# A change to a kernel

A Trainium2 kernel in Tile for eight cores. Each change is traced through the code before it is run; then its result is given, and at the end why.

## The inputs

From the reference program:

~~~python
kernel_name = 'mk_recurrent_d1_jaxref_r8_9f6400'
~~~

The reference program's inputs, by name, type and shape, before any split over the cores:

~~~text
L0_attn_x: bfloat16 [8, 256, 256]
L0_attn_w_dq: bfloat16 [192, 256]
L0_attn_w_uq: bfloat16 [256, 192]
L0_attn_w_dkv: bfloat16 [64, 256]
L0_attn_w_uk: bfloat16 [256, 64]
L0_attn_w_uv: bfloat16 [256, 64]
L0_attn_w_qr: bfloat16 [1024, 192]
L0_attn_w_kr: bfloat16 [1024, 256]
L0_attn_w_out: bfloat16 [256, 256]
L0_ffn_Wq: bfloat16 [256, 256]
L0_ffn_Wk: bfloat16 [256, 256]
L0_ffn_Wv: bfloat16 [256, 256]
L0_ffn_Wo: bfloat16 [256, 256]
L0_ffn_w_ln1: bfloat16 [256]
L0_ffn_w_ln2: bfloat16 [256]
L0_ffn_Wr: bfloat16 [8, 256]
L0_ffn_Wg: bfloat16 [8, 512, 256]
L0_ffn_Wu: bfloat16 [8, 512, 256]
L0_ffn_Wd: bfloat16 [8, 256, 512]
~~~

## The kernel

This version passes the check below.

~~~python
import ml_dtypes
import numpy as np
from concourse import mybir
import concourse.bass as bass
FP = mybir.dt.float32
BF = mybir.dt.bfloat16
AF = mybir.ActivationFunctionType
OP = mybir.AluOpType
N_WARM = 7
R_LO, R_HI = 2.0 ** -60, 2.0 ** 60
C = 112
def input_shard_spec():
    return {"L0_attn_x": (("core_a", "core_b", "hbm"), None, None)}
def _rope_tables():
    t = np.arange(256, dtype=np.float32)
    inv = (1.0 / 10000.0 ** (np.arange(0, 64, 2, dtype=np.float32) / 64)).astype(np.float32)
    f = t[:, None] * inv[None, :]
    c = np.concatenate([np.cos(f)] * 2, axis=-1)
    s = np.concatenate([-np.sin(f), np.sin(f)], axis=-1)
    tab = np.stack([c, s], axis=1)
    return np.ascontiguousarray(tab.reshape(2, 128, 2, 64).transpose(1, 0, 2, 3).reshape(128, 256)).astype(ml_dtypes.bfloat16)
def kernel(tc, ins, outs):
    nc = tc.nc
    tab_d = nc.inline_tensor(_rope_tables(), name="rope_tab")
    id_d = nc.inline_tensor(np.eye(128).astype(ml_dtypes.bfloat16), name="ident_tab")
    cst_d = nc.inline_tensor(np.concatenate([np.triu(np.ones((128, 128)), 1), np.tile(np.where(np.arange(1, 3 * C + 1) <= 256, np.arange(1, 3 * C + 1), -1), (128, 1))], 1).astype(ml_dtypes.bfloat16), name="cst_tab")
    with tc.sbuf_pool(name="w", bufs=1) as wp, tc.sbuf_pool(name="a", bufs=1) as ap, tc.psum_pool(name="ps", bufs=1) as pp:
        with tc.manual_schedule():
            _body(tc, nc, ins, outs[0], wp, ap, pp, tab_d, id_d, cst_d)
def _body(tc, nc, ins, out, wp, ap, pp, tab_d, id_d, cst_d):
    V, S, G, T, SY = nc.vector, nc.scalar, nc.gpsimd, nc.tensor, nc.sync
    def bank(name, tag="bank", bufs=6):
        return pp.tile([128, 512], FP, name=name, tag=tag, bufs=bufs)
    def bbank(name):
        return pp.tile([128, 1024], BF, name=name, tag="bank", bufs=6)
    x_sb = ap.tile([128, 2, 256], BF, name="x_sb")
    SY.dma_start(out=x_sb[:], in_=ins["L0_attn_x"][0].rearrange("(c p) e -> p c e", p=128))
    def nat(eng, name, src, c, p=128):
        t = wp.tile([p, c, src.shape[1]], BF, name=name)
        eng.dma_start(out=t[:], in_=src.rearrange("(c p) e -> p c e", p=p))
        return t
    wq_n = nat(S, "wq_n", ins["L0_ffn_Wq"], 2)
    ident = wp.tile([128, 128], BF, name="ident")
    SY.dma_start(out=ident[:], in_=id_d[:])
    wk_n = nat(SY, "wk_n", ins["L0_ffn_Wk"], 2)
    wv_n = nat(SY, "wv_n", ins["L0_ffn_Wv"], 2)
    wkrT = wp.tile([128, 2, 1024], BF, name="wkrT")
    SY.dma_start_transpose(out=wkrT[:], in_=ins["L0_attn_w_kr"][:, :])
    S.preload_act_table(AF.Sqrt)
    wln = wp.tile([128, 2, 2], BF, name="wln")
    with nc.allow_non_contiguous_dma(reason="tiny"):
        G.dma_start(out=wln[:, 0, :], in_=ins["L0_ffn_w_ln1"].rearrange("(c p) -> p c", p=128))
    wukv_n = wp.tile([128, 2, 2, 128], BF, name="wukv_n")
    wuq_n = wp.tile([128, 2, 256], BF, name="wuq_n")
    G.memset(wukv_n[:, :, :, 0:64], 0.0)
    G.memset(wuq_n[:, :, 64:128], 0.0)
    G.dma_start(out=wukv_n[:, 0, :, 64:128], in_=ins["L0_attn_w_uk"].rearrange("(c p) e -> p c e", p=128))
    G.dma_start(out=wukv_n[:, 1, :, 64:128], in_=ins["L0_attn_w_uv"].rearrange("(c p) e -> p c e", p=128))
    G.dma_start(out=wuq_n[:, :, 0:64], in_=ins["L0_attn_w_uq"][:, 0:64].rearrange("(c p) e -> p c e", p=128))
    G.dma_start(out=wuq_n[:, :, 128:256], in_=ins["L0_attn_w_uq"][:, 64:192].rearrange("(c p) e -> p c e", p=128))
    wo_n = nat(G, "wo_n", ins["L0_ffn_Wo"], 2)
    cst = wp.tile([128, 128 + 3 * C], BF, name="cst")
    G.dma_start(out=cst[:], in_=cst_d[:])
    upper, iota = cst[:, 0:128], cst[:, 128:128 + 3 * C]
    wlnb = wp.tile([128, 256], BF, name="wlnb")
    G.dma_start(out=wlnb[:], in_=ins["L0_ffn_w_ln2"].rearrange("(a e) -> a e", a=1).to_broadcast([128, 256]))
    wr_n = wp.tile([8, 256], BF, name="wr_n")
    G.dma_start(out=wr_n[:], in_=ins["L0_ffn_Wr"][:, :])
    wout_n = nat(G, "wout_n", ins["L0_attn_w_out"], 2)
    wqrA = wp.tile([128, 1, 1024], BF, name="wqrA")
    wqrB = wp.tile([128, 1, 1024], BF, name="wqrB")
    wgp, wup, wdp = [], [], []
    def moe_w(ep, parts="gud"):
        if "g" in parts:
            g_ = wp.tile([128, 2, 1024], BF, name=f"wg{ep}")
            SY.dma_start_transpose(out=g_[:], in_=ins["L0_ffn_Wg"][2 * ep:2 * ep + 2].rearrange("e i h -> (e i) h"))
            wgp.append(g_)
        if "u" in parts:
            u_ = wp.tile([128, 2, 1024], BF, name=f"wu{ep}")
            SY.dma_start_transpose(out=u_[:], in_=ins["L0_ffn_Wu"][2 * ep:2 * ep + 2].rearrange("e i h -> (e i) h"))
            wup.append(u_)
        if "d" in parts:
            d_ = wp.tile([128, 4, 512], BF, name=f"wd{ep}")
            SY.dma_start_transpose(out=d_[:], in_=ins["L0_ffn_Wd"][2 * ep:2 * ep + 2].rearrange("e h i -> (e h) i"))
            wdp.append(d_)
    moe_w(0)
    SY.dma_start_transpose(out=wqrA[:], in_=ins["L0_attn_w_qr"][:, 0:128])
    SY.dma_start_transpose(out=wqrB[:], in_=ins["L0_attn_w_qr"][:, 64:192])
    moe_w(1)
    wsrc = wp.tile([128, 512], BF, name="wsrc")
    V.memset(wsrc[:].bitcast(FP), 0.0)
    ones = wp.tile([128, 128], BF, name="ones")
    V.memset(ones[:], 1.0)
    nhalf = wp.tile([128, 4], FP, name="nhalf")
    V.memset(nhalf[:], -0.5)
    wqP = wp.tile([128, 2, 16, 32], BF, name="wqP")
    wkP = wp.tile([128, 2, 16, 32], BF, name="wkP")
    qtok = ap.tile([128, 2, 16, 128], BF, name="qtok")
    ktok = ap.tile([128, 2, 16, 128], BF, name="ktok")
    v2 = ap.tile([128, 2, 16, 17], BF, name="v2")
    v1 = ap.tile([128, 2, 16, 17], BF, name="v1")
    for t_ in (wqP, wkP):
        V.memset(t_[:, :, :, 16:32].bitcast(FP).rearrange("p a b c -> p (a b) c"), 0.0)
    for t_ in (v2, v1):
        V.memset(t_[:, :, :, 16:17], 1.0)
    for t_ in (ktok, qtok):
        G.memset(t_[:, :, :, 80:128].bitcast(FP).rearrange("p a b c -> p (a b) c"), 0.0)
    def warm(n, w=512):
        for _ in range(n):
            p = bank("warm")
            T.matmul(p[:, 0:w], lhsT=wsrc[:, 0:128], rhs=wsrc[:, 0:w], start=True, stop=True)
    def fill(n, w=512):
        ps = bank("fill", tag="acc", bufs=1)
        for _ in range(n):
            T.matmul(ps[:, 0:w], lhsT=wsrc[:, 0:128], rhs=wsrc[:, 0:w], start=True, stop=True, skip_group_check=True)
    warm(N_WARM)
    def cp(eng, o, i_):
        if eng is S:
            S.copy(o, i_)
        else:
            eng.tensor_copy(o, i_)
    def wtrans(dst, src, c, p, eng, name, pad=False):
        ps = bbank(name)
        m = c * p
        for kt in range(2):
            for j in range(c):
                T.transpose(ps[:, kt * m + j * p:kt * m + (j + 1) * p], src[:, j, kt * 128:(kt + 1) * 128], ident[0:p, 0:p])
        if pad:
            cp(eng, dst[:, :, :, 0:16].rearrange("p k h d -> p (k h) d"), ps[:, 0:2 * m].rearrange("p (h d) -> p h d", d=16))
        else:
            cp(eng, dst[:].rearrange("p k m -> p (k m)"), ps[:, 0:2 * m])
    st = ap.tile([128, 2, 6], FP, name="st")
    mv = ap.tile([128, 2, 2], FP, name="mv")
    for tt in range(2):
        V.bn_stats(st[:, tt, :], x_sb[:, tt, :])
    for tt in range(2):
        V.bn_aggr(mv[:, tt, :], st[:, tt, :])
    ve = ap.tile([128, 4], FP, name="ve")
    V.tensor_scalar(ve[:, 2:4], mv[:, :, 1], 1.0 + 1e-5, 1e-10, op0=OP.mult, op1=OP.add)
    V.tensor_scalar(ve[:, 0:2], mv[:, :, 1], 1e-5, None, op0=OP.add)
    rs = ap.tile([128, 4], FP, name="rs")
    S.activation(rs[:], ve[:], AF.Sqrt)
    S.preload_act_table(AF.Exp)
    tab = wp.tile([128, 2, 2, 64], BF, name="tab")
    S.dma_start(out=tab[:].rearrange("p a b c -> p (a b c)"), in_=tab_d[:])
    wd_n = wp.tile([128, 2, 256], BF, name="wd_n")
    S.dma_start(out=wd_n[0:64, 0, :], in_=ins["L0_attn_w_dq"][0:64, :])
    S.dma_start(out=wd_n[64:128, 0, :], in_=ins["L0_attn_w_dkv"][:, :])
    S.dma_start(out=wd_n[:, 1, :], in_=ins["L0_attn_w_dq"][64:192, :])
    V.reciprocal(rs[:], rs[:])
    rstd, rr = rs[:, 0:2], rs[:, 2:4]
    xn = ap.tile([128, 2, 256], FP, name="xn")
    xnb = ap.tile([128, 2, 256], BF, name="xnb")
    xn1 = ap.tile([128, 2, 256], BF, name="xn1")
    xnT = ap.tile([128, 2, 256], BF, name="xnT")
    xn1T = ap.tile([128, 2, 256], BF, name="xn1T")
    for tt in range(2):
        V.tensor_scalar(xn1[:, tt, :], x_sb[:, tt, :], mv[:, tt, 0:1], rr[:, tt:tt + 1], op0=OP.subtract, op1=OP.mult)
    wvT = wp.tile([128, 2, 256], BF, name="wvT")
    wtrans(wqP, wq_n, 2, 128, V, "tq", pad=True)
    wtrans(wkP, wk_n, 2, 128, V, "tk", pad=True)
    def transpose_tok(dst, src, wcol, name):
        ps = [bbank(name)]
        ps.append(bbank(name) if wcol is not None else ps[0])
        o = [0, 0 if wcol is not None else 256]
        for kt in range(2):
            for tt in range(2):
                T.transpose(ps[kt][:, o[kt] + tt * 128:o[kt] + (tt + 1) * 128], src[:, tt, kt * 128:(kt + 1) * 128], ident[:])
        if wcol is not None:
            V.tensor_scalar(dst[:, 0, :], ps[0][:, 0:256], wcol[:, 0:1], None, op0=OP.mult)
            S.activation(dst[:, 1, :], ps[1][:, 0:256], AF.Copy, scale=wcol[:, 1:2])
        else:
            V.tensor_copy(dst[:].rearrange("p a b -> p (a b)"), ps[0][:, 0:512])
    wlf = wp.tile([128, 2, 2], FP, name="wlf")
    V.tensor_copy(wlf[:, 0, :], wln[:, 0, :])
    transpose_tok(xn1T, xn1, wlf[:, 0, :], "tx1")
    qk2T = ap.tile([128, 4, 512], BF, name="qk2T")
    def qk2(b, eng):
        p = bank("qk")
        pk = bank("qk") if eng is None else p
        for (w_, o) in ((wqP, 0), (wkP, 256)):
            d_ = pk if o else p
            for kt in range(2):
                lh = w_[:, kt, 4 * b:4 * b + 4, :].rearrange("p s c -> p (s c)")
                T.matmul(d_[:, o:o + 256], lhsT=lh, rhs=xn1T[:, kt, :], start=(kt == 0 and (o == 0 or eng is None)), stop=(kt == 1), skip_group_check=True)
        if eng is None:
            S.copy(qk2T[:, b, 0:256], p[:, 0:256])
            V.tensor_copy(qk2T[:, b, 256:512], pk[:, 256:512])
        else:
            cp(eng, qk2T[:, b, :], p[:])
    def make_v(dst, lhs_fn, nk, rhs_fn, name, eng):
        p = bank(name)
        for tt in range(2):
            for kt in range(nk):
                T.matmul(p[:, tt * 256:(tt + 1) * 256], lhsT=lhs_fn(kt, tt), rhs=rhs_fn(kt), start=(kt == 0 and tt == 0), stop=(kt == nk - 1), skip_group_check=True)
        cp(eng, dst[:, :, :, 0:16].rearrange("p t h d -> p (t h) d"), p[:].rearrange("p (h d) -> p h d", d=16))
    rall = ap.tile([128, 4, 16], FP, name="rall")
    def attention(kf, qf, vt, scale, o_sb, name, tags, lag, gs):
        pts = {}
        state = {}
        def av(h):
            if h % 8 == 0:
                state["acc"] = bank(f"{name}acc", tag=tags[h // 8], bufs=1)
            acc = state["acc"]
            pT, hh = pts[h]
            c = (h % 8) * 17
            T.matmul(acc[:, c:c + 17], lhsT=pT[:, hh, 0:128], rhs=vt[:, 0, h, :], start=True, stop=True)
            T.matmul(acc[:, 136 + c:136 + c + 17], lhsT=pT[:, hh, 128:256], rhs=vt[:, 0, h, :], start=True, stop=False)
            T.matmul(acc[:, 136 + c:136 + c + 17], lhsT=pT[:, hh, 256:384], rhs=vt[:, 1, h, :], start=False, stop=True)
            if h % 8 == 7:
                g = h // 8
                a4 = acc[:, 0:272].rearrange("p (t h d) -> p t h d", t=2, d=17)
                rec = rall[:, (0 if name == "f" else 2) + g, :].rearrange("p (t h) -> p t h", t=2)
                V.reciprocal(rec, a4[:, :, :, 16])
                V.tensor_tensor(o_sb[:, :, g * 128:(g + 1) * 128].rearrange("p t (h d) -> p t h d", d=16), a4[:, :, :, 0:16],
                                rec.unsqueeze(3).to_broadcast([128, 2, 8, 16]), op=OP.mult)
        ng = 16 // gs
        def scores(g, parts=None):
            for js in (parts or (range(gs),)):
                sc = {j: bank(f"{name}sc") for j in js}
                for j in js:
                    T.matmul(sc[j][:, 0:256], lhsT=kf(gs * g + j, 0), rhs=qf(gs * g + j, 0, 256), start=True, stop=True)
                for j in js:
                    T.matmul(sc[j][:, 256:384], lhsT=kf(gs * g + j, 1), rhs=qf(gs * g + j, 128, 256), start=True, stop=True)
                for j in js:
                    if j % 2 == 0:
                        pT = ap.tile([128, 2, 384], BF, name=f"{name}pT", tag="pT", bufs=8)
                    S.activation(pT[:, j % 2, :], sc[j][:, 0:384], AF.Exp, scale=scale)
                    pts[gs * g + j] = (pT, j % 2)
                    if j % 2 == 1:
                        dg = pT[:].rearrange("p h (b q) -> p h b q", b=3)[:, :, 0:3:2, :]
                        G.affine_select(dg, dg, pattern=[[0, 2], [0, 2], [1, 128]], compare_op=OP.is_ge, fill=0.0, base=0, channel_multiplier=-1)
        def values(g):
            for j in range(gs):
                av(gs * g + j)
        def steps():
            for g in range(ng + lag):
                if g < ng:
                    scores(g)
                if g >= lag:
                    values(g - lag)
                yield
        return scores, values, steps()
    def out_proj1(o_sb, name):
        oT = ap.tile([128, 2, 2, 128], BF, name=f"{name}oT")
        for tt in range(2):
            pt = bbank(f"{name}ot")
            for kt in range(2):
                T.transpose(pt[:, kt * 128:(kt + 1) * 128], o_sb[:, tt, kt * 128:(kt + 1) * 128], ident[:])
            cp(V if name == "f" else S, oT[:, tt].rearrange("p a b -> p (a b)"), pt[:, 0:256])
        return oT
    def out_proj2(oT, wT, name):
        prs = []
        for tt in range(2):
            pr = bank(f"{name}pr")
            for kt in range(2):
                T.matmul(pr[:, 0:256], lhsT=oT[:, tt, kt, :], rhs=wT[:, kt, :], start=(kt == 0), stop=(kt == 1))
            prs.append(pr)
        return prs
    wdT = wp.tile([128, 2, 256], BF, name="wdT")
    wukvT = wp.tile([128, 2, 256], BF, name="wukvT")
    wuqT = wp.tile([128, 2, 256], BF, name="wuqT")
    woutT = wp.tile([128, 2, 256], BF, name="woutT")
    woT = wp.tile([128, 2, 256], BF, name="woT")
    cA = ap.tile([128, 256], BF, name="cA")
    cB = ap.tile([128, 256], BF, name="cB")
    qT = ap.tile([128, 16, 256], BF, name="qT")
    kT = ap.tile([128, 16, 256], BF, name="kT")
    def lat(d_, a, eng):
        p = bank("pc")
        for kt in range(2):
            T.matmul(p[:, 0:256], lhsT=wdT[:, kt, a:a + 128], rhs=xnT[:, kt, :], start=(kt == 0), stop=(kt == 1))
        cp(eng, d_[:], p[:, 0:256])
    def b_kv(eng):
        p = bbank("pwu")
        for kv in range(2):
            for c in range(2):
                T.transpose(p[:, kv * 256 + c * 128:kv * 256 + (c + 1) * 128], wukv_n[:, kv, c, :], ident[:])
        cp(eng, wukvT[:].rearrange("p a b -> p (a b)"), p[:, 0:512])
    def b_q(eng):
        p = bbank("pwq")
        for ab in range(2):
            for c in range(2):
                T.transpose(p[:, ab * 256 + c * 128:ab * 256 + (c + 1) * 128], wuq_n[:, c, ab * 128:(ab + 1) * 128], ident[:])
        cp(eng, wuqT[:].rearrange("p a b -> p (a b)"), p[:, 0:512])
    def tok_step(isq, tt):
        tok, tT = (qtok, qT) if isq else (ktok, kT)
        ts = slice(tt * 128, (tt + 1) * 128)
        raw = ap.tile([128, 16, 64], BF, name="raw", bufs=3)
        rot = ap.tile([128, 16, 64], BF, name="rot", bufs=3)
        def mm(hf):
            p = bank("pq")
            cs = slice(hf * 512, (hf + 1) * 512)
            if isq:
                T.matmul(p[:], lhsT=cA[:, ts], rhs=wqrA[:, 0, cs], start=True, stop=False)
                T.matmul(p[:], lhsT=cB[:, ts], rhs=wqrB[:, 0, cs], start=False, stop=True)
            else:
                for kt in range(2):
                    T.matmul(p[:], lhsT=xnT[:, kt, ts], rhs=wkrT[:, kt, cs], start=(kt == 0), stop=(kt == 1))
            cp(S, raw[:, hf * 8:(hf + 1) * 8, :].rearrange("p a b -> p (a b)"), p[:])
        def content(eng=V):
            p = bank("pcn")
            if isq:
                T.matmul(p[:, 0:256], lhsT=cA[:, ts], rhs=wuqT[:, 0, :], start=True, stop=False)
                T.matmul(p[:, 0:256], lhsT=cB[:, ts], rhs=wuqT[:, 1, :], start=False, stop=True)
            else:
                T.matmul(p[:, 0:256], lhsT=cA[:, ts], rhs=wukvT[:, 0, :], start=True, stop=True)
            cp(eng, tok[:, tt, :, 64:80], p[:, 0:256].rearrange("p (h d) -> p h d", d=16))
        def rotate(e0=G, e1=V):
            for hf, eng in ((0, e0), (1, e1)):
                sb = tab[:, tt, 1, hf * 32:hf * 32 + 32].unsqueeze(1).to_broadcast([128, 16, 32])
                eng.tensor_tensor(rot[:, :, hf * 32:hf * 32 + 32], raw[:, :, 32 - hf * 32:64 - hf * 32], sb, op=OP.mult)
        def cosm(eng=V):
            cosb = tab[:, tt, 0, :].unsqueeze(1).to_broadcast([128, 16, 64])
            eng.tensor_tensor(tok[:, tt, :, 0:64], raw[:], cosb, op=OP.mult)
        def late(eng=V):
            eng.tensor_tensor(tok[:, tt, :, 0:64], tok[:, tt, :, 0:64], rot[:], op=OP.add)
            SY.dma_start_transpose(out=tT[:, :, ts], in_=tok[:, tt].rearrange("p h c -> p (h c)"))
        return mm, content, rotate, cosm, late
    o2_sb = ap.tile([128, 2, 256], BF, name="o2_sb")
    o1_sb = ap.tile([128, 2, 256], BF, name="o1_sb")
    P_, A_, _ = attention(
        lambda h, kb: qk2T[32 * (h % 4):32 * (h % 4) + 16, h // 4, 256 + kb * 128:256 + (kb + 1) * 128],
        lambda h, a, b: qk2T[32 * (h % 4):32 * (h % 4) + 16, h // 4, a:b],
        v2, 0.25, o2_sb, "f", ("acc", "y"), 1, 4)
    _, _, att1 = attention(
        lambda h, kb: kT[0:80, h, kb * 128:(kb + 1) * 128],
        lambda h, a, b: qT[0:80, h, a:b],
        v1, float(1.0 / np.sqrt(80.0)), o1_sb, "m", ("acc", "acc"), 3, 2)
    def run(gen, n):
        for _ in range(n):
            next(gen, None)
    k0 = tok_step(False, 0)
    k1 = tok_step(False, 1)
    q0 = tok_step(True, 0)
    q1 = tok_step(True, 1)
    halves = (range(0, 2), range(2, 4))
    qk2(0, None)
    qk2(1, V)
    P_(0)
    qk2(2, V)
    for tt in range(2):
        V.tensor_scalar(xnb[:, tt, :], x_sb[:, tt, :], mv[:, tt, 0:1], rstd[:, tt:tt + 1], op0=OP.subtract, op1=OP.mult)
    wtrans(wvT, wv_n, 2, 128, V, "tv")
    P_(1, halves)
    transpose_tok(xnT, xnb, None, "tx")
    P_(2, halves[:1])
    qk2(3, V)
    make_v(v2, lambda kt, tt: xn1T[:, kt, tt * 128:(tt + 1) * 128], 2, lambda kt: wvT[:, kt, :], "v2p", V)
    P_(2, halves[1:])
    P_(3, halves)
    for tt in range(2):
        V.tensor_scalar(xn[:, tt, :], x_sb[:, tt, :], mv[:, tt, 0:1], rstd[:, tt:tt + 1], op0=OP.subtract, op1=OP.mult)
    A_(0)
    wtrans(wdT, wd_n, 2, 128, V, "td")
    A_(1)
    b_kv(V)
    lat(cA, 0, V)
    A_(2)
    A_(3)
    wtrans(woT, wo_n, 2, 128, V, "two")
    lat(cB, 128, S)
    G.memset(wqrA[64:128, 0, :], 0.0)
    x2 = ap.tile([128, 2, 256], FP, name="x2")
    sq = ap.tile([128, 2, 256], BF, name="sq")
    ss = ap.tile([128, 2], FP, name="ss")
    oTf = out_proj1(o2_sb, "f")
    b_q(V)
    prs = out_proj2(oTf, woT, "f")
    for tt in range(2):
        V.tensor_tensor(x2[:, tt, :], prs[tt][:, 0:256], xn[:, tt, :], op=OP.add)
    wrT = wp.tile([128, 2, 8], BF, name="wrT")
    S.activation(sq[:, 0, :], x2[:, 0, :], AF.Square, scale=1.0 / 16, accum_out=ss[:, 0:1])
    k0[0](0)
    k0[0](1)
    k1[0](0)
    k1[0](1)
    V.scalar_tensor_tensor(sq[:, 1, :], in0=x2[:, 1, :], scalar=1.0 / 256, in1=x2[:, 1, :], op0=OP.mult, op1=OP.mult, accum_out=ss[:, 1:2])
    r2 = ap.tile([128, 2], FP, name="r2")
    x2w = ap.tile([128, 2, 256], FP, name="x2w")
    G.tensor_scalar(ss[:], ss[:], 1e-5, None, op0=OP.add)
    G.tensor_tensor(r2[:], ss[:], nhalf[:, 0:2], op=OP.pow)
    V.tensor_tensor(x2w[:], x2[:], wlnb[:].unsqueeze(1).to_broadcast([128, 2, 256]), op=OP.mult)
    pw = bbank("pw")
    for kt in range(2):
        T.transpose(pw[:, kt * 8:kt * 8 + 8], wr_n[:, kt * 128:(kt + 1) * 128], ident[0:8, 0:8])
    V.tensor_copy(wrT[:].rearrange("p a b -> p (a b)"), pw[:, 0:16])
    k0[1]()
    fill(2)
    xn2 = ap.tile([128, 2, 256], BF, name="xn2")
    xn2T = ap.tile([128, 2, 256], BF, name="xn2T")
    V.tensor_scalar(xn2[:, 0, :], x2w[:, 0, :], r2[:, 0:1], None, op0=OP.mult)
    S.activation(xn2[:, 1, :], x2w[:, 1, :], AF.Copy, scale=r2[:, 1:2])
    k0[2]()
    q0[0](0)
    q0[0](1)
    k0[3]()
    transpose_tok(xn2T, xn2, None, "tx2")
    moe_w(2, "gu")
    q0[2](G, G)
    k1[1]()
    fill(1)
    def logits():
        pl = bank("pl")
        for tt in range(2):
            for kt in range(2):
                T.matmul(pl[:, tt * 8:tt * 8 + 8], lhsT=xn2T[:, kt, tt * 128:(tt + 1) * 128], rhs=wrT[:, kt, :], start=(kt == 0 and tt == 0), stop=(kt == 1), skip_group_check=True)
        return pl
    pl = logits()
    cw = ap.tile([128, 2, 8], BF, name="cw")
    posm = ap.tile([128, 2, 8], FP, name="posm")
    cnt = ap.tile([128, 8], FP, name="cnt")
    ovi = ap.tile([1, 1], mybir.dt.int32, name="ovi")
    def route_a(pl, mid=None):
        top = ap.tile([128, 2, 8], FP, name="top")
        lg = pl[:, 0:16].rearrange("p (a b) -> p a b", a=2)
        for tt in range(2):
            V.max(top[:, tt, :], lg[:, tt, :])
        mk = ap.tile([128, 2, 8], BF, name="mk")
        V.tensor_tensor(mk[:], lg, top[:, :, 1:2].to_broadcast([128, 2, 8]), op=OP.is_ge)
        df = ap.tile([128, 2, 8], FP, name="df")
        V.tensor_tensor(df[:], lg, top[:, :, 0:1].to_broadcast([128, 2, 8]), op=OP.subtract)
        ex = ap.tile([128, 2, 8], FP, name="ex")
        S.activation(ex[:], df[:], AF.Exp)
        if mid is not None:
            mid()
        po = bank("po")
        T.matmul(po[:, 0:16], lhsT=upper, rhs=mk[:].rearrange("p a b -> p (a b)"), start=True, stop=False, skip_group_check=True)
        T.matmul(po[:, 8:16], lhsT=ones[:], rhs=mk[:, 0, :], start=False, stop=True, skip_group_check=True)
        T.matmul(po[:, 16:24], lhsT=ones[:], rhs=mk[:, 0, :], start=False, stop=False, skip_group_check=True)
        T.matmul(po[:, 16:24], lhsT=ones[:], rhs=mk[:, 1, :], start=False, stop=True, skip_group_check=True)
        V.scalar_tensor_tensor(posm[:].rearrange("p a b -> p (a b)"), in0=po[:, 0:16], scalar=1.0, in1=mk[:].rearrange("p a b -> p (a b)"),
                               op0=OP.add, op1=OP.mult)
        return ex, mk, po
    def route_b(ex, mk, po):
        cu = ap.tile([128, 2, 8], FP, name="cu")
        den = ap.tile([128, 2], FP, name="den")
        for tt in range(2):
            V.scalar_tensor_tensor(cu[:, tt, :], in0=ex[:, tt, :], scalar=1.0, in1=mk[:, tt, :], op0=OP.mult, op1=OP.mult, accum_out=den[:, tt:tt + 1])
        V.reciprocal(den[:], den[:])
        V.scalar_tensor_tensor(cw[:], in0=cu[:], scalar=0.5, in1=den[:].unsqueeze(2).to_broadcast([128, 2, 8]), op0=OP.mult, op1=OP.mult)
        V.tensor_scalar(cnt[:], po[:, 16:24], float(C), None, op0=OP.is_gt)
    y_box = {}
    Ps, PT, wc, xg, ams, yEs = {}, {}, {}, {}, {}, {}
    def sel_p(e, off=0, eng=V):
        Ps[e] = ap.tile([128, 2, C], BF, name="Ps", bufs=3)
        for tt in range(2):
            eng.tensor_scalar(Ps[e][:, tt, :], iota[:, off:off + C], posm[:, tt, e:e + 1], None, op0=OP.is_equal)
    def gather(e, eng):
        p = bank("xgp")
        for hb in range(2):
            for tt in range(2):
                T.matmul(p[:, hb * C:(hb + 1) * C], lhsT=xn2[:, tt, hb * 128:(hb + 1) * 128], rhs=Ps[e][:, tt, :], start=(tt == 0), stop=(tt == 1))
        xg[e] = ap.tile([128, 2, C], BF, name="xg", bufs=3)
        cp(eng, xg[e][:].rearrange("p a b -> p (a b)"), p[:, 0:2 * C])
    def trans_p(e, eng):
        p = bank("pwt")
        pb = p[:].bitcast(BF)
        for tt in range(2):
            T.transpose(pb[0:C, tt * 128:(tt + 1) * 128], Ps[e][:, tt, :], ident[:])
        for tt in range(2):
            T.matmul(p[0:C, 256:257], lhsT=Ps[e][:, tt, :], rhs=cw[:, tt, e:e + 1], start=(tt == 0), stop=(tt == 1), skip_group_check=True)
        PT[e] = ap.tile([C, 2, 128], BF, name="PT", bufs=4)
        wc[e] = ap.tile([C, 1], FP, name="wc", bufs=4)
        cp(eng, PT[e][:].rearrange("p a b -> p (a b)"), pb[0:C, 0:256])
        V.tensor_copy(wc[e][:], p[0:C, 256:257])
    def hidden(e, hu_act=True, mid=None):
        def mm(w_, nm):
            p = bank(nm)
            for ib in range(4):
                i0 = (e % 2) * 512 + ib * 128
                for kt in range(2):
                    T.matmul(p[:, ib * C:(ib + 1) * C], lhsT=w_[e // 2][:, kt, i0:i0 + 128], rhs=xg[e][:, kt, :], start=(kt == 0), stop=(kt == 1))
            return p
        hg = mm(wgp, "hg")
        th = ap.tile([128, 4 * C], BF, name="th", bufs=3)
        S.activation(th[:], hg[:, 0:4 * C], AF.Tanh, scale=0.5)
        if mid is not None:
            mid()
        hu = mm(wup, "hu")
        gh = ap.tile([128, 4 * C], BF, name="gh", bufs=3)
        V.scalar_tensor_tensor(gh[:], in0=th[:], scalar=1.0, in1=hg[:, 0:4 * C], op0=OP.add, op1=OP.mult)
        am = ap.tile([128, 4 * C], BF, name="am", bufs=3)
        ams[e] = am
        if hu_act:
            hb = ap.tile([128, 4 * C], BF, name="hb", bufs=3)
            S.copy(hb[:], hu[:, 0:4 * C])
            return lambda: V.tensor_tensor(am[:], gh[:], hb[:], op=OP.mult)
        return lambda: V.tensor_tensor(am[:], gh[:], hu[:, 0:4 * C], op=OP.mult)
    def down(e, eng):
        p = bank("yE")
        for ib in range(4):
            T.matmul(p[0:C, 0:256], lhsT=ams[e][:, ib * C:(ib + 1) * C], rhs=wdp[e // 2][:, ib, (e % 2) * 256:(e % 2) * 256 + 256], start=(ib == 0), stop=(ib == 3))
        yEs[e] = ap.tile([C, 256], BF, name="yEs", bufs=3)
        if eng is S:
            S.activation(yEs[e][:], p[0:C, 0:256], AF.Copy, scale=wc[e][:])
        else:
            V.tensor_scalar(yEs[e][:], p[0:C, 0:256], wc[e][:], None, op0=OP.mult)
    def scatter(e, first=False, last=False):
        if "y" not in y_box:
            y_box["y"] = pp.tile([128, 2, 256], FP, name="y", tag="y", bufs=1)
        y = y_box["y"]
        for tt in range(2):
            T.matmul(y[:, tt, :], lhsT=PT[e][:, tt, :], rhs=yEs[e][:], start=(first and tt == 0), stop=last, skip_group_check=True)
    def plain_pass(off, first=False):
        sel_p(0, off)
        gather(0, S)
        trans_p(0, S)
        sel_p(1, off)
        for e in range(8):
            am_op = hidden(e)
            if e < 7:
                gather(e + 1, S)
                trans_p(e + 1, S)
            am_op()
            if e >= 1:
                down(e - 1, S)
                scatter(e - 1, first=first and e == 1, last=True)
            if e < 6:
                sel_p(e + 2, off)
        down(7, S)
        scatter(7, last=True)
    s_sb = ap.tile([128, 2, 256], BF, name="s_sb")
    rt = route_a(pl, lambda: q1[0](0))
    sel_p(0)
    gather(0, S)
    k0[4]()
    q0[1](S)
    k1[2]()
    sel_p(1)
    k1[3]()
    route_b(*rt)
    k1[4]()
    q0[3]()
    sel_p(2)
    q0[4]()
    att = lambda n=1: run(att1, n)
    for e in range(8):
        am_op = hidden(e, e < 4 or e == 7, att if 5 <= e < 7 else None)
        if e == 0:
            q1[0](1)
            q1[1](S)
            q1[2](G, G)
        if e < 4:
            am_op()
        if e == 2:
            make_v(v1, lambda kt, tt: cA[:, tt * 128:(tt + 1) * 128], 1, lambda kt: wukvT[:, 1, :], "v1p", V)
        if e == 3:
            wtrans(woutT, wout_n, 2, 128, V, "tout")
        if e == 0:
            trans_p(0, S)
        if e + 1 < 8:
            gather(e + 1, S if e < 4 else V)
            trans_p(e + 1, S if e < 4 else V)
        if e >= 4:
            am_op()
        if 4 <= e < 7:
            att()
        if e >= 1:
            down(e - 1, S if e < 5 or e == 7 else V)
        if e >= 2:
            scatter(e - 2, first=(e == 2))
        if 0 < e < 6:
            sel_p(e + 2, eng=G if e < 4 else V)
        if e == 0:
            q1[3]()
        if e == 1:
            q1[4]()
            moe_w(2, "d")
            moe_w(3)
        if 4 <= e < 7:
            att(2)
        if e == 2:
            ovf = ap.tile([1, 1], FP, name="ovf")
            V.tensor_reduce(ovf[:], cnt[0:1, :], axis=mybir.AxisListType.X, op=OP.add)
            V.tensor_copy(ovi[:], ovf[:])
        if e == 5:
            over = nc.values_load(ovi[0:1, 0:1], min_val=0, max_val=8, skip_runtime_bounds_check_because="a count of at most 8 experts")
    every0 = ap.tile([128, 8, 258], BF, name="every0")
    every1 = ap.tile([128, 8, 256], BF, name="every1")
    res0 = ap.tile([128, 258], BF, name="res0")
    res1 = ap.tile([128, 256], BF, name="res1")
    def range_flag():
        ok = ap.tile([128, 64], FP, name="okr")
        okc = ap.tile([128, 1], FP, name="okc")
        rf = rall[:].rearrange("p a b -> p (a b)")
        V.tensor_scalar(ok[:], rf, R_LO, None, op0=OP.is_ge)
        V.scalar_tensor_tensor(ok[:], in0=rf, scalar=R_HI, in1=ok[:], op0=OP.is_le, op1=OP.mult, accum_out=okc[:])
        badc = ap.tile([128, 1], BF, name="badc")
        V.tensor_scalar(badc[:], okc[:], -1.0, 64.0, op0=OP.mult, op1=OP.add)
        pf = bank("pf")
        T.matmul(pf[:, 0:1], lhsT=ones[:], rhs=badc[:], start=True, stop=True)
        V.tensor_copy(res0[:, 256:258], pf[:, 0:1].to_broadcast([128, 2]))
    def finish():
        y = y_box["y"]
        pairs = ((res0, every0), (res1, every1))
        for tt in range(2):
            o2 = ap.tile([128, 256], FP, name=f"o2{tt}")
            V.tensor_tensor(o2[:], y[:, tt, :], x2[:, tt, :], op=OP.add)
            th = ap.tile([128, 256], BF, name=f"fth{tt}")
            S.activation(th[:], o2[:], AF.Tanh, scale=0.5)
            os_ = ap.tile([128, 256], BF, name=f"os{tt}")
            V.tensor_tensor(os_[:], o2[:], s_sb[:, tt, :], op=OP.mult)
            gs = ap.tile([128, 256], BF, name=f"gs{tt}")
            V.scalar_tensor_tensor(gs[:], in0=th[:], scalar=1.0, in1=os_[:], op0=OP.add, op1=OP.mult)
            V.tensor_tensor(pairs[tt][0][:, 0:256], gs[:], x_sb[:, tt, :], op=OP.add)
        with tc.collective(replica_groups=[list(range(8))], shared_outs=[every0[:], every1[:]], sems=2) as cc:
            for (res, every), sem in zip(pairs, cc.sems):
                cc.remote_dma_broadcast_einops(every[:], res[:], remote_sem=sem, repeat="R p f -> S p R f")
            for tt, ((res, every), sem) in enumerate(zip(pairs, cc.sems)):
                cc.wait_inc(sem, 16, acquire=[every[:]])
                SY.dma_start(out=out[:, tt * 128:(tt + 1) * 128, :].rearrange("b p e -> p b e"), in_=every[:, :, 0:256])
    oTm = out_proj1(o1_sb, "m")
    scatter(6)
    down(7, S)
    range_flag()
    prs1 = out_proj2(oTm, woutT, "m")
    scatter(7, last=True)
    for tt in range(2):
        S.activation(s_sb[:, tt, :], prs1[tt][:, 0:256], AF.Copy, scale=0.5)
    with tc.If(over != 0, preferred_fallthrough_block=False):
        plain_pass(C)
        plain_pass(2 * C)
    finish()
    anyf = ap.tile([1, 1], FP, name="anyf")
    V.tensor_reduce(anyf[:], every0[0:1, :, 256], axis=mybir.AxisListType.X, op=OP.max)
    anyi = ap.tile([1, 1], mybir.dt.int32, name="anyi")
    V.tensor_copy(anyi[:], anyf[:])
    flag = nc.values_load(anyi[0:1, 0:1], min_val=0, max_val=8192, skip_runtime_bounds_check_because="a count of at most 8192 elements")
    def safe_attention(kf, qf, vt, scale, o_sb):
        for h in range(16):
            for tt in range(2):
                nk = 128 * (tt + 1)
                sc = bank("zsc")
                T.matmul(sc[:, 0:nk], lhsT=qf(h, tt * 128, tt * 128 + 128), rhs=kf(h, nk), start=True, stop=True)
                sf = ap.tile([128, 256], FP, name="zsf", bufs=2)
                S.activation(sf[:, 0:nk], sc[:, 0:nk], AF.Copy, scale=scale)
                dg = sf[:, tt * 128:nk]
                G.affine_select(dg, dg, pattern=[[-1, 128]], compare_op=OP.is_ge, fill=-3.0e38, base=0, channel_multiplier=1)
                mx = ap.tile([128, 1], FP, name="zmx", bufs=2)
                V.tensor_reduce(mx[:], sf[:, 0:nk], axis=mybir.AxisListType.X, op=OP.max)
                V.tensor_scalar(sf[:, 0:nk], sf[:, 0:nk], mx[:], None, op0=OP.subtract)
                pb = ap.tile([128, 256], BF, name="zpb", bufs=2)
                S.activation(pb[:, 0:nk], sf[:, 0:nk], AF.Exp)
                pt = bbank("zpt")
                for kb in range(tt + 1):
                    T.transpose(pt[:, kb * 128:(kb + 1) * 128], pb[:, kb * 128:(kb + 1) * 128], ident[:])
                pts = ap.tile([128, 256], BF, name="zps", bufs=2)
                V.tensor_copy(pts[:, 0:nk], pt[:, 0:nk])
                ac = bank("zac")
                for kb in range(tt + 1):
                    T.matmul(ac[:, 0:17], lhsT=pts[:, kb * 128:(kb + 1) * 128], rhs=vt[:, kb, h, :], start=(kb == 0), stop=(kb == tt))
                rc = ap.tile([128, 1], FP, name="zrc", bufs=2)
                V.reciprocal(rc[:], ac[:, 16:17])
                V.tensor_scalar(o_sb[:, tt, h * 16:(h + 1) * 16], ac[:, 0:16], rc[:], None, op0=OP.mult)
    with tc.If(flag != 0, preferred_fallthrough_block=False):
        safe_attention(
            lambda h, n: qk2T[32 * (h % 4):32 * (h % 4) + 16, h // 4, 256:256 + n],
            lambda h, a, b: qk2T[32 * (h % 4):32 * (h % 4) + 16, h // 4, a:b], v2, 0.25, o2_sb)
        safe_attention(lambda h, n: kT[0:80, h, 0:n], lambda h, a, b: qT[0:80, h, a:b], v1, float(1.0 / np.sqrt(80.0)), o1_sb)
        prs1 = out_proj2(out_proj1(o1_sb, "m"), woutT, "m")
        for tt in range(2):
            S.activation(s_sb[:, tt, :], prs1[tt][:, 0:256], AF.Copy, scale=0.5)
        prs = out_proj2(out_proj1(o2_sb, "f"), woT, "f")
        for tt in range(2):
            V.tensor_tensor(x2[:, tt, :], prs[tt][:, 0:256], xn[:, tt, :], op=OP.add)
            V.scalar_tensor_tensor(sq[:, tt, :], in0=x2[:, tt, :], scalar=1.0 / 256, in1=x2[:, tt, :], op0=OP.mult, op1=OP.mult, accum_out=ss[:, tt:tt + 1])
        G.tensor_scalar(ss[:], ss[:], 1e-5, None, op0=OP.add)
        G.tensor_tensor(r2[:], ss[:], nhalf[:, 0:2], op=OP.pow)
        V.tensor_tensor(x2w[:], x2[:], wlnb[:].unsqueeze(1).to_broadcast([128, 2, 256]), op=OP.mult)
        for tt in range(2):
            V.tensor_scalar(xn2[:, tt, :], x2w[:, tt, :], r2[:, tt:tt + 1], None, op0=OP.mult)
        transpose_tok(xn2T, xn2, None, "tx2")
        route_b(*route_a(logits()))
        y_box.clear()
        plain_pass(0, True)
        plain_pass(C)
        plain_pass(2 * C)
        finish()
~~~

## The check

Each version is built for the chip and then run in the instruction-level simulator with its race detector on. The run must end, and the outputs must be finite and agree with the reference within bounds. A version can fail by a data race, a semaphore race, a deadlock, NaN or inf, wrong values, a read of memory that it has not written, or a refusal by the build. The simulator fills memory that was never written with NaN and refuses most reads of bytes that still belong to an earlier tile. Tile gives a tile its slot at its first write; tiles of one tag take their slots in the order in which the code first writes them, while other ready work may be reordered; a deadlock over slots is found when the kernel is built.

## Change 1, to the kernel above

~~~diff
--- before.py
+++ after.py
@@ -58,6 +58,10 @@
     G.dma_start(out=wukv_n[:, 1, :, 64:128], in_=ins["L0_attn_w_uv"].rearrange("(c p) e -> p c e", p=128))
     G.dma_start(out=wuq_n[:, :, 0:64], in_=ins["L0_attn_w_uq"][:, 0:64].rearrange("(c p) e -> p c e", p=128))
     G.dma_start(out=wuq_n[:, :, 128:256], in_=ins["L0_attn_w_uq"][:, 64:192].rearrange("(c p) e -> p c e", p=128))
+    wd_n = wp.tile([128, 2, 256], BF, name="wd_n")
+    G.dma_start(out=wd_n[0:64, 0, :], in_=ins["L0_attn_w_dq"][0:64, :])
+    G.dma_start(out=wd_n[64:128, 0, :], in_=ins["L0_attn_w_dkv"][:, :])
+    G.dma_start(out=wd_n[:, 1, :], in_=ins["L0_attn_w_dq"][64:192, :])
     wo_n = nat(G, "wo_n", ins["L0_ffn_Wo"], 2)
     cst = wp.tile([128, 128 + 3 * C], BF, name="cst")
     G.dma_start(out=cst[:], in_=cst_d[:])
@@ -67,6 +71,8 @@
     wr_n = wp.tile([8, 256], BF, name="wr_n")
     G.dma_start(out=wr_n[:], in_=ins["L0_ffn_Wr"][:, :])
     wout_n = nat(G, "wout_n", ins["L0_attn_w_out"], 2)
+    tab = wp.tile([128, 2, 2, 64], BF, name="tab")
+    G.dma_start(out=tab[:].rearrange("p a b c -> p (a b c)"), in_=tab_d[:])
     wqrA = wp.tile([128, 1, 1024], BF, name="wqrA")
     wqrB = wp.tile([128, 1, 1024], BF, name="wqrB")
     wgp, wup, wdp = [], [], []
@@ -103,8 +109,6 @@
         V.memset(t_[:, :, :, 16:32].bitcast(FP).rearrange("p a b c -> p (a b) c"), 0.0)
     for t_ in (v2, v1):
         V.memset(t_[:, :, :, 16:17], 1.0)
-    for t_ in (ktok, qtok):
-        G.memset(t_[:, :, :, 80:128].bitcast(FP).rearrange("p a b c -> p (a b) c"), 0.0)
     def warm(n, w=512):
         for _ in range(n):
             p = bank("warm")
@@ -141,12 +145,6 @@
     rs = ap.tile([128, 4], FP, name="rs")
     S.activation(rs[:], ve[:], AF.Sqrt)
     S.preload_act_table(AF.Exp)
-    tab = wp.tile([128, 2, 2, 64], BF, name="tab")
-    S.dma_start(out=tab[:].rearrange("p a b c -> p (a b c)"), in_=tab_d[:])
-    wd_n = wp.tile([128, 2, 256], BF, name="wd_n")
-    S.dma_start(out=wd_n[0:64, 0, :], in_=ins["L0_attn_w_dq"][0:64, :])
-    S.dma_start(out=wd_n[64:128, 0, :], in_=ins["L0_attn_w_dkv"][:, :])
-    S.dma_start(out=wd_n[:, 1, :], in_=ins["L0_attn_w_dq"][64:192, :])
     V.reciprocal(rs[:], rs[:])
     rstd, rr = rs[:, 0:2], rs[:, 2:4]
     xn = ap.tile([128, 2, 256], FP, name="xn")
@@ -360,7 +358,14 @@
     A_(3)
     wtrans(woT, wo_n, 2, 128, V, "two")
     lat(cB, 128, S)
+    wrT = wp.tile([128, 2, 8], BF, name="wrT")
+    pw = bbank("pw")
+    for kt in range(2):
+        T.transpose(pw[:, kt * 8:kt * 8 + 8], wr_n[:, kt * 128:(kt + 1) * 128], ident[0:8, 0:8])
+    S.copy(wrT[:].rearrange("p a b -> p (a b)"), pw[:, 0:16])
     G.memset(wqrA[64:128, 0, :], 0.0)
+    for t_ in (ktok, qtok):
+        G.memset(t_[:, :, :, 80:128].bitcast(FP).rearrange("p a b c -> p (a b) c"), 0.0)
     x2 = ap.tile([128, 2, 256], FP, name="x2")
     sq = ap.tile([128, 2, 256], BF, name="sq")
     ss = ap.tile([128, 2], FP, name="ss")
@@ -369,37 +374,29 @@
     prs = out_proj2(oTf, woT, "f")
     for tt in range(2):
         V.tensor_tensor(x2[:, tt, :], prs[tt][:, 0:256], xn[:, tt, :], op=OP.add)
-    wrT = wp.tile([128, 2, 8], BF, name="wrT")
     S.activation(sq[:, 0, :], x2[:, 0, :], AF.Square, scale=1.0 / 16, accum_out=ss[:, 0:1])
     k0[0](0)
     k0[0](1)
-    k1[0](0)
-    k1[0](1)
     V.scalar_tensor_tensor(sq[:, 1, :], in0=x2[:, 1, :], scalar=1.0 / 256, in1=x2[:, 1, :], op0=OP.mult, op1=OP.mult, accum_out=ss[:, 1:2])
     r2 = ap.tile([128, 2], FP, name="r2")
     x2w = ap.tile([128, 2, 256], FP, name="x2w")
     G.tensor_scalar(ss[:], ss[:], 1e-5, None, op0=OP.add)
     G.tensor_tensor(r2[:], ss[:], nhalf[:, 0:2], op=OP.pow)
     V.tensor_tensor(x2w[:], x2[:], wlnb[:].unsqueeze(1).to_broadcast([128, 2, 256]), op=OP.mult)
-    pw = bbank("pw")
-    for kt in range(2):
-        T.transpose(pw[:, kt * 8:kt * 8 + 8], wr_n[:, kt * 128:(kt + 1) * 128], ident[0:8, 0:8])
-    V.tensor_copy(wrT[:].rearrange("p a b -> p (a b)"), pw[:, 0:16])
     k0[1]()
-    fill(2)
     xn2 = ap.tile([128, 2, 256], BF, name="xn2")
     xn2T = ap.tile([128, 2, 256], BF, name="xn2T")
     V.tensor_scalar(xn2[:, 0, :], x2w[:, 0, :], r2[:, 0:1], None, op0=OP.mult)
     S.activation(xn2[:, 1, :], x2w[:, 1, :], AF.Copy, scale=r2[:, 1:2])
     k0[2]()
-    q0[0](0)
-    q0[0](1)
+    k1[0](0)
     k0[3]()
     transpose_tok(xn2T, xn2, None, "tx2")
+    k1[0](1)
+    k1[2](G, G)
+    q0[0](0)
     moe_w(2, "gu")
-    q0[2](G, G)
     k1[1]()
-    fill(1)
     def logits():
         pl = bank("pl")
         for tt in range(2):
@@ -407,6 +404,9 @@
                 T.matmul(pl[:, tt * 8:tt * 8 + 8], lhsT=xn2T[:, kt, tt * 128:(tt + 1) * 128], rhs=wrT[:, kt, :], start=(kt == 0 and tt == 0), stop=(kt == 1), skip_group_check=True)
         return pl
     pl = logits()
+    q0[0](1)
+    q0[2](G, G)
+    wtrans(woutT, wout_n, 2, 128, S, "tout")
     cw = ap.tile([128, 2, 8], BF, name="cw")
     posm = ap.tile([128, 2, 8], FP, name="posm")
     cnt = ap.tile([128, 8], FP, name="cnt")
@@ -526,31 +526,27 @@
     gather(0, S)
     k0[4]()
     q0[1](S)
-    k1[2]()
     sel_p(1)
+    route_b(*rt)
     k1[3]()
-    route_b(*rt)
     k1[4]()
+    sel_p(2, eng=G)
     q0[3]()
-    sel_p(2)
     q0[4]()
     att = lambda n=1: run(att1, n)
     for e in range(8):
         am_op = hidden(e, e < 4 or e == 7, att if 5 <= e < 7 else None)
-        if e == 0:
-            q1[0](1)
-            q1[1](S)
-            q1[2](G, G)
         if e < 4:
             am_op()
         if e == 2:
             make_v(v1, lambda kt, tt: cA[:, tt * 128:(tt + 1) * 128], 1, lambda kt: wukvT[:, 1, :], "v1p", V)
-        if e == 3:
-            wtrans(woutT, wout_n, 2, 128, V, "tout")
-        if e == 0:
-            trans_p(0, S)
         if e + 1 < 8:
             gather(e + 1, S if e < 4 else V)
+            if e == 0:
+                q1[0](1)
+                q1[1](S)
+                q1[2](G, G)
+                trans_p(0, S)
             trans_p(e + 1, S if e < 4 else V)
         if e >= 4:
             am_op()
~~~

### Trace

1. The diff, in order.
 - Hunks 1-2: `wd_n` (three DMAs) and `tab` (one DMA) are now issued from `G`.
 - Hunks 3 and 5: the `ktok`/`qtok` memsets of columns 80:128 move from the preamble to after the `wqrA` memset.
 - Hunk 4: the old `S.dma_start` lines for `tab` and `wd_n` go.
 - Hunk 5: `wrT` and `pw` (tag "bank") move up, evacuated by `S.copy`.
 - Hunk 6: the old `wrT`/`pw` lines and both `fill` calls (tag "acc") go. `k1[0]` moves after `k0[2]`, `k1[2]` becomes `(G, G)`, and `q0[0](0)` stays ahead of the logits.
 - Hunk 7: `q0[0](1)`, `q0[2]` and the `woutT` transpose follow the logits.
 - Hunk 8: `route_b` precedes `k1[3]`, `sel_p(2)` goes to `G`, `q1[0](1)`, `q1[1]`, `q1[2]` and `trans_p(0)` follow `gather(1)`, and the e==3 `wtrans` goes.

2. `wd_n` and `tab`. Is either name read before its new write? The first read of `wd_n` is `wtrans(wdT, wd_n, 2, 128, V, "td")`, far below. `tab` is first read in `k0[2]()`. Both tiles are created once under the same names. The three `wd_n` pieces cover partitions 0:64 and 64:128 of chunk 0 and all of chunk 1, which are disjoint and complete: 64+64 and 128 rows. They are plain bf16 copies, legal on the GpSimd queue. The `G` DMA count rises from 10 to 14. Each consumer depends on its own tile, and semaphores come from the framework.

3. `ktok`/`qtok` memsets. The readers of columns 80:128 are the `late` transposes, `in_=tok[:, tt]...`, all issued much later (`k0[4]()` after `gather(0, S)`). The other writers touch 64:80 (`content`) and 0:64 (`cosm`, `late`). The memset stands in program order before the first `content`, `k0[1]()`. Before the transpose, all 128 columns have a writer: 0:64, 64:80, 80:128. The transposes run on `SY`, so their wait on `G` is a tracked tile dependency. No unwritten bytes remain.

4. `wrT`. It needs `wr_n` (a `G` DMA in the preamble) and `ident`, both earlier. `T.transpose` writes 8 columns at 0 and 8 at 8 of a bf16 bank, and `S.copy` reads `pw[:, 0:16]` from PSUM into bf16 SBUF, which ScalarE may do. Each transpose has even count and unit step from a 4-byte boundary (offsets 0 and 16 bytes), so the Trainium skill's pairwise transpose write lands in place. The only reader is `logits()`, later. The rescue branch reads the same `wrT`, still live.

5. `raw`, bufs=3. First writes before: k0, k1, q0, q1. After: `k0[0](0)`, then `k1[0](0)` after `k0[2]()`, then `q0[0](0)`, then q1 in `route_a(pl, lambda: q1[0](0))`. The order is the same. The fourth tile, q1's, needs k0's slot, whose last readers are `k0[2]()` and `k0[3]()`; both stand before `transpose_tok(xn2T, ...)`. Those readers need only k0's copies and `tab`, so q1's `S` copy does not wait on anything behind it.

6. `rot`, bufs=3. First writes before: k0, q0, k1, q1. After: k0, k1, q0, q1. Does q1 find a slot? It needs k0's, freed by the add in `k0[4]()`, which precedes the loop; `q1[2](G, G)` is at e=0. On VectorE, `k0[4]()` waits on k0's `G` half, at the front of the `G` order. No loop forms.

7. Completeness of `raw` at each rotation. `k1[2](G, G)` follows `k1[0](1)`. `q0[2](G, G)` follows `q0[0](1)`. `q1[2](G, G)` follows `q1[0](1)`, now after `gather(1)`. `k1[3]` and `k1[4]` come after `k1[2]`; `q0[3]` and `q0[4]` after `q0[2]`; `q1[3]` late in e=0. GpSimd takes SBUF operands only in these, so no PSUM operand reaches it.

8. PSUM "bank", 6 slots. Could the longer gap between `pl` and its readers starve TensorE? Live in program order: `pl`, then pq (read at once by `S`), then tout (read at once by `S`). `route_a` then reads `pl` through `V.max`, `mk` and `df`. Then pq of q1 and `po`. That is five tiles in all even counted without release, under six. `po` stays until `route_b`; between them are one xgp, one pcn, and no more, since `k0[4]` uses no bank. At e=0: hg and hu with all readers issued inside `hidden` (`hu_act` true), then xgp, pq, pcn, pwt, pwt, each with its reader next. No reader stands behind more than six banks.

9. Removed `fill`. It wrote "acc" (bufs=1) with no reader. "acc" next goes to `macc`, whose predecessor is now the first `facc`, read by `V.reciprocal` and `V.tensor_tensor` in `A_(1)`. The second `facc` is in "y", also read before `y`. `macc` is started by its own `start=True` matmuls, so no data from `fill` was needed.

10. `woutT` earlier. `wout_n` is loaded in the `G` preamble. The transpose now ends in `cp(S, ...)`, SBUF bf16 from PSUM. Readers: `out_proj2(oTm, woutT, "m")` and the rescue path. The e==3 removal leaves exactly one writer.

11. Routing. `route_b(*rt)` needs `ex`, `mk` and `po`, all issued in `route_a`, and writes `cw` and `cnt`. `cw` is read in `trans_p(0)` at e=0, after. `cnt` is read at e=2. `sel_p(2, eng=G)` reads `iota` and `posm` in SBUF; the same operation is already issued on `G` for experts 3 to 5. `Ps`, bufs=3: 0, 1, 2 take three slots; `sel_p(3)` at e=1 needs `Ps[0]`, last read in `trans_p(0)` at e=0. At e=5, `sel_p(7)` needs `Ps[4]`, last read by `trans_p(4)` at e=3. `PT` (4) and `xg` (3) keep their order.

12. Cross-engine cycles. `G` order is now: memsets, `ss`, `r2`, rotations of k0, k1, q0, then `sel_p(2)`, then q1. The `r2` pow stands before every rotation, and `xn2` needs only it. `gather(2)` waits on the `G` select, which waits on `posm` and on earlier rotations whose `raw` copies are already ahead on `S`. Nothing in that chain waits on `gather(2)`.

13. Values. Operand ranges and scales are unchanged; only engines and order move.

14. No fault is found. The riskiest new access is q1's reuse of the `raw` and `rot` slots in the changed order, closed by `k0[3]()` and `k0[4]()` standing before it. Next is the late `ktok`/`qtok` memset, which still precedes every `late` transpose. The version is expected to pass.

Verdict before the run: it passes the check (chance of passing: 90 in 100).

### Result

The version passed the check.

## Why change 1 passed

A near version read memory that it had not written, or went out of bounds:

~~~text
concourse.bass_interp.WorkerFailure: Worker process crashed during simulation: 1 (exit code 1), 2 (exit code 1), 3 (exit code 1), 4 (exit code 1), 5 (exit code 1), 6 (exit code 1), 7 (exit code 1), 8 (exit code 1)
Worker 1 raised RuntimeError: Attempt to read data for sbuf tensor raw_250 (id: 67) accessed memory that's partially uninitialized
(The other workers' errors are in this exception's `raised`, and on stderr.)
~~~

From that version to this one:

~~~diff
--- before.py
+++ after.py
@@ -394,7 +394,7 @@
     transpose_tok(xn2T, xn2, None, "tx2")
     k1[0](1)
+    k1[2](G, G)
     q0[0](0)
     moe_w(2, "gu")
-    q0[2](G, G)
     k1[1]()
     def logits():
@@ -406,4 +406,5 @@
     pl = logits()
     q0[0](1)
+    q0[2](G, G)
     wtrans(woutT, wout_n, 2, 128, S, "tout")
     cw = ap.tile([128, 2, 8], BF, name="cw")
@@ -526,11 +527,10 @@
     k0[4]()
     q0[1](S)
-    k1[2]()
     sel_p(1)
+    route_b(*rt)
     k1[3]()
-    route_b(*rt)
     k1[4]()
+    sel_p(2, eng=G)
     q0[3]()
-    sel_p(2)
     q0[4]()
     att = lambda n=1: run(att1, n)
@@ -541,13 +541,12 @@
         if e == 2:
             make_v(v1, lambda kt, tt: cA[:, tt * 128:(tt + 1) * 128], 1, lambda kt: wukvT[:, 1, :], "v1p", V)
-        if e == 0:
-            trans_p(0, S)
         if e + 1 < 8:
             gather(e + 1, S if e < 4 else V)
+            if e == 0:
+                q1[0](1)
+                q1[1](S)
+                q1[2](G, G)
+                trans_p(0, S)
             trans_p(e + 1, S if e < 4 else V)
-        if e == 0:
-            q1[0](1)
-            q1[1](S)
-            q1[2](G, G)
         if e >= 4:
             am_op()
~~~

The place most easily broken is the split of `q0`'s projection. `mm(hf)` fills only `raw[:, hf * 8:(hf + 1) * 8, :]`, 8 of 16 heads per call. `rotate` reads `raw[:, :, 32 - hf * 32:64 - hf * 32]`, which is all 16 heads. The change puts `q0[0](0)` before `logits()` and `q0[0](1)` after it. The rotation stays right because `q0[2](G, G)` now stands directly behind `q0[0](1)`, so both copies come earlier in program order and Tile orders the reads after them.

The near version issued `q0[2](G, G)` after `moe_w(2, "gu")`, between `q0[0](0)` and `q0[0](1)`. Heads 8 to 15 then had no earlier writer, so no dependency existed to wait for. Its message, `raw_250` "partially uninitialized", fits this. It does not name the token step, but the order of the calls leaves only `q0`: in the near version `k0[2]()`, `k1[2]()` and `q1[2](G, G)` each followed both of their halves. `q0`'s tile is the third of `bufs=3`, a slot not used before, which agrees with unwritten rather than stale bytes.

The deciding rule, from the code and the message: a read is ordered only after writes issued before it, and for an engine read like this rotation every byte it reads needs one.

On a chip. No chip run of this version is shown, and a pass in the simulator leaves that open.

The trace in hindsight. The forecast was right. Step 7 decided it: "`q0[2](G, G)` follows `q0[0](1)`", with the same test made for `k1` and `q1`.

Step 14 ranks wrongly: "The riskiest new access is q1's reuse of the `raw` and `rot` slots". The near run failed on `raw` rotated with a half missing, the place step 7 had closed.

Step 12, "`xn2` needs only it": `xn2` also reads `x2w`, which VectorE writes earlier; the conclusion stands.

The recounts hold: 10 to 14 `G` DMAs, five "bank" tiles, `rot` order k0, k1, q0, q1, `Ps[4]` last read at e=3. The pass settles the slot and deadlock doubts of steps 5, 6, 8 and 12 for the checker.

To carry over. When a tile's fill is split into two calls and other work is moved between them, check that every whole-tile reader comes after the second call in program order. Tile orders a read only behind writes already issued.
